# A change to a kernel

A Trainium2 kernel in raw Bass. Each change is traced through the code before it is run; then its result is given, and at the end why.

## The inputs

From the reference program:

~~~python
kernel_name = 'mk_gnn_preln_d4_gnn_r16_56ef97'
~~~

The reference program's inputs, by name, type and shape:

~~~text
x: float32 [3125, 128]
src: int32 [100000]
dst: int32 [100000]
edge_weight: float32 [100000]
L0_gnn_W_msg: float32 [2, 256, 256]
L0_gnn_b_msg: float32 [2, 256]
L0_gnn_W_ih: float32 [2, 384, 256]
L0_gnn_W_hh: float32 [2, 384, 128]
L0_gnn_b_ih: float32 [2, 384]
L0_gnn_b_hh: float32 [2, 384]
L1_gnn_W: float32 [128, 128]
L1_gnn_b: float32 [128]
L2_gnn_W_src: float32 [128, 128]
L2_gnn_b_src: float32 [128]
L2_gnn_W_dst: float32 [128, 128]
L2_gnn_b_dst: float32 [128]
L2_gnn_W_v: float32 [128, 128]
L2_gnn_b_v: float32 [128]
L3_gnn_W1: float32 [128, 128]
L3_gnn_b1: float32 [128]
L3_gnn_W_self: float32 [128, 128]
L3_gnn_W_neigh: float32 [128, 128]
L3_gnn_b_sage: float32 [128]
L3_gnn_W2: float32 [128, 128]
L3_gnn_b2: float32 [128]
~~~

## The kernel

This version passes the check below. Parts that the changes do not touch are left out, as marked.

~~~python
import concourse.bass as bass
from concourse import mybir
from contextlib import ExitStack
N = 3125
E = 100000
P = 128
F = 128
NBR = -(-N // P)
NB = 28
NG = NB // 4
TAIL = N - (NBR - 1) * P
TILE = 128
# ... lines 13 to 17 left out
EB = 7
TR = EB * P
FULL = E // TILE
# ... lines 21 to 24 left out
WIN = 256
NT = -(-E // TILE)
NW = NT // 2
NCH = 7
CW = 512
# ... lines 30 to 36 left out
NQ = NCH * len(GRP)
NTL = NCH * NBR
# ... lines 39 to 46 stand in the diff
    ctx = ExitStack()
    with ctx:
        def sb(name, shape, dt=f32):
            return ctx.enter_context(nc.sbuf_tensor(name, shape, dt))
        def sem(name):
            return ctx.enter_context(nc.semaphore(name))
        def dram(name, shape, dt=f32):
            return nc.dram_tensor(name, shape, dt).ap()
        cut_d = dram("cut_d", (TR * TILE,), bf16)
# ... lines 56 to 61 stand in the diff
        run_d = dram("run_d", (NC * CE + NB * P, F))
        run_z = run_d.rearrange("(p k e) f -> p k (e f)", p=P, e=7)
        frac_d = dram("frac_d", (NC * CE, 2 * F))
        X = sb("X", [P, NBR, F])
# ... lines 66 to 70 left out
        HT = HTx[:, 0:NB * P]
        AT = V[:, :, :].rearrange("p b c -> p (b c)")
        VT = sb("VT", [P, NB * P])
# ... lines 74 to 82 left out
        ident = sb("ident", [P, P])
        ones = sb("ones", [P, P])
        dst_i, src_i, w_t, dst_f = (VT[:, k * TR:(k + 1) * TR].rearrange("p (b e) -> p b e", e=TILE) for k in range(4))
        dst_i, src_i = dst_i.bitcast(i32), src_i.bitcast(i32)
        src_e = sb("src_e", [P, TR])
        head_e = sb("head_e", [P, TR])
        w_e = sb("w_e", [P, TR])
        prev_i = sb("prev_i", [P, EB], i32)
# ... lines 91 to 94 left out
        onesb = sb("onesb", [P, TILE], bf16)
# ... lines 96 to 104 left out
        gate_i = sb("gate_i", [1, 32], i32)
# ... lines 106 to 116 left out
        carry = HTx[0:1, 2 * TR:3 * TR + 1]
        cprev = sb("cprev", [P, EB])
        bmul = sb("bmul", [3, NBR * P])
        split3 = sb("split3", [P, NBR, F], bf16)
        iota_c = sb("iota_c", [P, CW])
# ... lines 122 to 131 stand in the diff
        ST = sb("ST", [P, 2, CE])
        OSF = sb("OSF", [P, 2, CT, 2 * F])
# ... lines 134 to 142 left out
        big = G[:, :, :, :].rearrange("p a b c -> p (a b c)")
# ... lines 144 to 153 left out
        lead = V[:, EB:2 * EB, :]
        head_t = V[:, 2 * EB:3 * EB, :]
        S_t = V[:, 3 * EB:4 * EB, :]
        m2 = M2[:, :, :, :].rearrange("p a b c -> p (a b c)")
        src_f, first_t = (m2[:, k * TR:(k + 1) * TR].rearrange("p (b e) -> p b e", e=TILE) for k in range(2))
# ... lines 159 to 169 stand in the diff
        degb = big[:, 0:NBR * P]
        dst_t, prev_t, col_t, tmp_t, sel = vf[:, 0:784], vf[:, 784:784 + 785], vf[:, 1570:1570 + 784], vf[:, 2356:2356 + 784], vf[:, 3140:3140 + P]
        pay = D01[:, :, :].rearrange("p a b -> p (a b)")[:, 0:4 * NW].rearrange("p (w k u) -> p w k u", k=2, u=2)
        mk = masks[:, :, :, :].rearrange("p a b c -> p (a b c)")
        xsp = mk[:, 0:3 * CW].rearrange("p (m k f) -> p m k f", m=3, f=F)
# ... lines 175 to 179 left out
        ring = [osf[:, 0:2048], osf[:, 2048:4096], ST[:, :, :].rearrange("p a b -> p (a b)").bitcast(bf16),
                mring[:, :, :].rearrange("p a b -> p (a b)")]
        PS = ctx.enter_context(nc.psum_tensor("PS", [P, 8, 512], f32))
# ... lines 183 to 189 left out
        prevld = sem("prevld")
        cst2 = sem("cst2")
        cst = sem("cst")
        pst = sem("pst")
        maskst = sem("maskst")
# ... lines 195 to 203 stand in the diff
        dnm = sem("dnm")
        degd = sem("degd")
# ... lines 206 to 265 left out
        filled = sem("filled")
        runz = sem("runz")
# ... lines 268 to 278 stand in the diff
        cnst = [sem(f"cnst{k}") for k in range(4)]
        cld = [sem(f"cld{k}") for k in range(4)]
# ... lines 281 to 292 left out
        BQ, B2 = 0, 384
        SZ = NBR * P * CW
# ... lines 295 to 303 stand in the diff
            for tile, name in ((src_i, "src"), (dst_i, "dst"), (w_t, "edge_weight")):
                nfull = FULL // P
                sp.dma_start(tile[:, 0:nfull, :], a[name][0:nfull * P * TILE].rearrange("(b p e) -> p b e", p=P, e=TILE)).then_inc(eld, 16)
                sp.dma_start(tile[0:FULL - nfull * P, nfull, :], a[name][nfull * P * TILE:FULL * TILE].rearrange("(p e) -> p e", e=TILE)).then_inc(eld, 16)
                sp.dma_start(tile[FULL - nfull * P:FULL - nfull * P + 1, nfull, 0:REST], a[name][FULL * TILE:E].rearrange("(o e) -> o e", o=1)).then_inc(eld, 16)
            def fill(j):
                sp.dma_start(adj_d[j * SZ:(j + 1) * SZ, :].rearrange("(p k c) u -> p k (c u)", p=P, c=CW),
                             rb[:, 0:2 * CW].unsqueeze(1).to_broadcast([P, NBR, 2 * CW])).then_inc(fsem[j], 16)
            sp.wait_ge(zeroed, 1)
            fill(ORDER[0])
# ... lines 314 to 319 stand in the diff
            sp.dma_start(cut_d.rearrange("(b p e) -> p b e", p=P, e=TILE), cut_t).then_inc(maskst, 16)
            sp.wait_ge(segm, 1)
            sp.dma_start(seg_d.rearrange("(b p e) -> p b e", p=P, e=TILE), seg_t).then_inc(segst, 16)
            sp.wait_ge(wsumd, 1)
            sp.dma_start(wsum_d.rearrange("(b p e) o -> p b (e o)", p=P, e=TILE), S_t).then_inc(wsumst, 16)
            for k in range(4):
                sp.dma_start(run_z[:, k * 29:(k + 1) * 29, :], rb[:, 0:896].unsqueeze(1).to_broadcast([P, 29, 896])).then_inc(runz, 16)
# ... lines 327 to 329 left out
            def cnt_load(q):
                j, (b0, nb) = ORDER[q // len(GRP)], GRP[q % len(GRP)]
                sp.dma_start(ring[q % 4][:, 0:nb * CW].rearrange("p (b c) -> p b c", c=CW), cnt_d[j, :, b0:b0 + nb, :]).then_inc(cld[q % 4], 16)
            def cnt_store(q):
                j, (b0, nb) = FIRST[q // len(GRP)], GRP[q % len(GRP)]
# ... lines 335 to 341 stand in the diff
                        j = FIRST[n // NBR]
                        sp.wait_ge(gdn, sp.value_load(gate_i[0:1, NSG + j:NSG + j + 1], min_val=1, max_val=NSG) if j < 6 else NSG)
# ... lines 344 to 364 left out
            def att_pass():
                sp.wait_ge(segst, 16)
                def load(h, c):
                    at = bass.ds(c * CE, CE)
                    sp.dma_start(GZ[:, h, :, :], run_d[at, :].rearrange("(k e) f -> e k f", e=TILE)).then_inc(gld[h], 16)
                    sp.dma_start(mring[:, h, :], cut_d[at].partition_broadcast(P)).then_inc(gld[h], 16)
                    sp.dma_start(sring[:, h, :], seg_d[at].partition_broadcast(P)).then_inc(gld[h], 16)
                def store(q, c):
                    sp.wait_ge(ev, c + 1)
                    sp.dma_start(frac_d[bass.ds(c * CE, CE), :].rearrange("(k e) f -> e k f", e=TILE), OSF[:, q, :, :]).then_inc(odma[q], 16)
                for h in range(R):
                    load(h, h)
                def body(i, first, last):
                    for h in range(R):
                        c = i * R + h
                        if not last:
                            sp.wait_ge(dif, c + 1)
                            load(h, c + R)
                        if not (first and h < 2):
                            store(h % 2, c - 2)
# ... lines 385 to 399 left out
            sp.wait_ge(tfg, 16 * EB)
# ... lines 401 to 410 left out
            sp.dma_start(out[0:(NBR - 1) * P, :].rearrange("(j p) f -> p j f", p=P), X[:, 0:NBR - 1, :]).then_inc(zsem, 16)
            sp.dma_start(out[(NBR - 1) * P:N, :], X[0:TAIL, NBR - 1, :]).then_inc(zsem, 16)
            sp.wait_ge(zsem, 32)
        @block.gpsimd
        def _(pool):
            pool.memset(ident[:, :], 0.0).then_inc(cst, 1)
# ... lines 417 to 419 left out
            pool.affine_select(out=nident[:, :], in_=nident[:, :], compare_op=ALU.not_equal, fill=-1.0, base=0,
                               pattern=[[-1, P]], channel_multiplier=1).then_inc(cst2, 1)
            pool.iota(nval_i[:, :], pattern=[[P, NB]], base=0, channel_multiplier=1).then_inc(cst, 1)
            pool.memset(sel, 0.0).then_inc(cst2, 1)
            pool.wait_ge(cst2, 3)
            pool.affine_select(out=sel, in_=sel, compare_op=ALU.not_equal, fill=1.0, base=1 - P,
                               pattern=[[0, P]], channel_multiplier=1).then_inc(cst2, 1)
            pool.iota(xcol_i.rearrange("p (w k) -> p w k", k=2), pattern=[[1, 392], [0, 2]], base=X0, channel_multiplier=0).then_inc(cst2, 1)
            pool.memset(tri[:, :], 1.0).then_inc(cst2, 1)
            pool.wait_ge(cst2, 6)
            pool.affine_select(out=tri[:, :], in_=tri[:, :], compare_op=ALU.is_gt, fill=0.0, base=0,
                               pattern=[[1, P]], channel_multiplier=-1).then_inc(cst2, 1)
            pool.iota(iota_c[:, :].bitcast(i32), pattern=[[1, CW]], base=0, channel_multiplier=0).then_inc(cst2, 1)
            pool.wait_ge(cst, 1)
            pool.affine_select(out=ident[:, :], in_=ident[:, :], compare_op=ALU.not_equal, fill=1.0, base=0,
# ... lines 435 to 454 stand in the diff
                pool.wait_ge(wsumst, 16)
                for j in range(NBR):
                    rows_of(wlast[:, j:j + 1], wsum_d, last_i[:, j:j + 1], wg)
            def att_pass():
                pool.wait_ge(mev, MEV_L2 + NG)
                for j in range(NBR):
                    pool.indirect_dma_start(run_d, bass.IndirectOffsetOnAxis(ap=head_i[:, j:j + 1], axis=0), V[:, j, :], None).then_inc(zsc, 16)
# ... lines 462 to 484 left out
        def _(pe):
# ... lines 486 to 501 left out
            for n, (tab, ready, b0) in enumerate(((src_f, srcd, 0), (w_t, srcd, 2), (dst_f, dstd, 4))):
                pe.wait_ge(ready, 1)
                for b in range(EB):
                    last = nc.tensor.transpose(PS[:, b0 + b // 4, (b % 4) * P:(b % 4 + 1) * P], tab[:, b, :], ident[:, :])
                last.then_inc(pst, 1)
            pe.wait_ge(cst2, 4)
# ... lines 508 to 540 stand in the diff
                if n >= 2:
                    pe.wait_ge(tre, n - 1)
# ... lines 543 to 566 left out
            for b in range(EB):
                last = nc.tensor.transpose(PS[:, 4 + b // 4, (b % 4) * P:(b % 4 + 1) * P], head_t[:, b, :], ident[:, :])
# ... lines 569 to 577 stand in the diff
                    if ci >= 2:
                        pe.wait_ge(aev0, ci - 1)
# ... lines 580 to 602 left out
                pe.wait_ge(fadd, NCH)
# ... lines 604 to 606 left out
                pe.wait_ge(aev0, NCH)
                pe.wait_ge(dgr, NCH)
# ... lines 609 to 612 left out
            def dense_pass(d, tile, after):
                f = {"n": 0}
                def fold(bank, w):
# ... lines 616 to 618 left out
                    pe.wait_ge(ohd, NCH * d + f["n"])
# ... lines 620 to 623 left out
                for ci, j in enumerate(ORDER):
                    bank = 6 if ci == 0 else 4 + ci % 2
                    if ci >= 3:
                        pe.wait_ge(aev, NCH * (d - 1) + AEV[ci - 2])
# ... lines 628 to 655 left out
            def att_pass():
# ... lines 657 to 682 left out
                def body(i, first, final):
                    for h in range(R):
                        c, q = i * R + h, h % 2
                        if not (final and h == R - 1):
                            front(i + (h + 1) // R, (h + 1) % R, c + 1, first and h < 1)
                        pe.wait_ge(gfront, GF * c + 1)
                        if q == 0:
                            pe.wait_ge(carried, i * (R // 2) + h // 2 + 1)
                        if not (first and h < 2):
                            pe.wait_ge(gback, GB * (c - 2) + GB)
                        nc.tensor.matmul(PS[:, 4 + q, :], ident[:, :], RB[:, q * CE:(q + 1) * CE], start=True, stop=False)
                        nc.tensor.matmul(PS[:, 4 + q, :], nident[:, :], RB[:, q * CE + 1:(q + 1) * CE + 1], start=False, stop=False)
                        nc.tensor.matmul(PS[:, q, :], nident[:, :], RB[:, q * CE + 1:(q + 1) * CE + 1], start=False, stop=True, skip_group_check=True)
                        nc.tensor.matmul(PS[:, 4 + q, :], identb[:, :], mring[:, h, :], start=False, stop=True).then_inc(dif, 1)
                        if not (final and h == R - 1):
                            lift(1 - q, c + 1)
                            values((h + 1) % R, c + 1, first and h < 1)
                        if not (first and h < 2):
                            turn_back(q, c - 2, first)
# ... lines 702 to 781 left out
            def scale(g):
# ... lines 783 to 805 left out
        def _(act):
            state = {"tr": 0, "mm": 0, "gr": 0}
            def take(dests):
                for d in dests:
                    n = state["tr"]
                    act.wait_ge(tr, n + 1)
                    nc.scalar.activation(d, PS[:, 4 + n % 2, 0:d.free_size()], ACT.Copy).then_inc(tre, 1)
# ... lines 813 to 819 left out
            def take_agg(d, cols, raw, after):
                raw()
                nc.scalar.activation(xcols[:, 0:NW], PS[:, 6, X0 - 6 * CW:X0 - 6 * CW + NW], ACT.Copy).then_inc(xev, 1)
                for n, ci in enumerate([1, 0, 2, 3, 4, 5, 6]):
                    j, bank = ORDER[ci], 6 if ci == 0 else 4 + ci % 2
                    act.wait_ge(acc, NCH * (d - 1) + n + 1)
                    nc.scalar.activation(cols[:, j * CW:j * CW + KB(j) * P], PS[:, bank, 0:KB(j) * P], ACT.Copy).then_inc(aev, 1)
# ... lines 827 to 831 left out
            def att_pass():
                def fifth(q, c, young):
# ... lines 834 to 836 left out
                    nc.scalar.activation(Ee[:, q, :], PS[:, q, :], ACT.Relu, scale=-0.8).then_inc(ge, 1)
# ... lines 838 to 844 left out
                def body(i, first, final):
                    for h in range(R):
                        c, q = i * R + h, h % 2
                        if not (final and h == R - 1):
                            fifth(1 - q, c + 1, first and h < 1)
                        act.wait_ge(dif, c + 1)
                        nc.scalar.activation(PS[:, 4 + q, :], PS[:, 4 + q, :], ACT.Exp)
                        if not (first and h < 2):
                            act.wait_ge(gback, GB * (c - 2) + GB)
                        nc.scalar.activation(D01[:, q, CE:2 * CE], PS[:, q, :], ACT.Exp).then_inc(gx, 1)
                        if first and h >= 2:
                            take_out(q, c - 2, None)
                        elif not first:
                            take_out(q, c - 2, i * 2 + h // 2 - 1)
# ... lines 859 to 865 left out
            for t in range(2):
# ... lines 867 to 870 left out
                act.dma_start(bmcol[:, t, :], a["L0_gnn_b_msg"][t].rearrange("(q p) -> p q", p=P), allow_slow_non_contiguous=True).then_inc(ldw, 16)
# ... lines 872 to 874 left out
            for k, n in enumerate(("L1_gnn_W", "L3_gnn_W1", "L3_gnn_W_self", "L3_gnn_W_neigh", "L3_gnn_W2")):
                act.dma_start(WD[:, k, :], a[n]).then_inc(ldw, 16)
            act.dma_start(brow[0:1, B2:B2 + P], a["L3_gnn_b2"].rearrange("(o f) -> o f", o=1)).then_inc(ldw, 16)
            act.dma_start(bcol[:, 0:1], a["L3_gnn_b1"].rearrange("(f o) -> f o", o=1)).then_inc(ldw, 16)
# ... lines 879 to 891 stand in the diff
                act.dma_start(bgate[2:3, t, 0:256], a["L0_gnn_b_hh"][t:t + 1, 0:256]).then_inc(ldb, 16)
# ... lines 893 to 910 stand in the diff
                act.wait_ge(pwt, t + 1)
                for half in range(2):
                    nc.scalar.activation(US[:, t, half, :], PS[:, 6 + half, 0:384], ACT.Copy)
# ... lines 914 to 920 stand in the diff
                    act.wait_ge(gdone, (ci + 1) * len(GRP))
                    if ci == NCH - 1:
                        nc.scalar.activation(xcols[:, 0:NW], PS[:, s, X0 - 6 * CW:X0 - 6 * CW + NW], ACT.Copy)
                        nc.scalar.activation(xdeg[:, 0:NW], PS[:, 2 + s, X0 - 6 * CW:X0 - 6 * CW + NW], ACT.Copy).then_inc(xev, 1)
                    n = slice(j * CW, j * CW + KB(j) * P)
                    nc.scalar.activation(AT[:, n], PS[:, s, 0:KB(j) * P], ACT.Copy)
                    real = min(KB(j) * P, N - j * CW)
                    nc.scalar.activation(VT[:, j * CW:j * CW + real], PS[:, 2 + s, 0:real], ACT.Copy).then_inc(aev0, 1)
                for j in range(NCH):
                    act.wait_ge(fadd, j + 1)
                    n = slice(j * CW, j * CW + KB(j) * P)
                    nc.scalar.activation(bmul[0:1, n], degb[0:1, n], ACT.Copy).then_inc(dgr, 1)
            for r in range(2):
                if r:
                    take(groups(HT))
                def gates(g):
# ... lines 937 to 942 left out
                    nc.scalar.activation(omz.rearrange("p (k c) -> p k c", c=P)[:, n, :], PS[:, n, 128:256], ACT.Sigmoid, scale=-1.0).then_inc(gact, 1)
# ... lines 944 to 966 left out
            for g in range(NG):
# ... lines 968 to 972 left out
                nc.scalar.activation(V[:, 4 * g:4 * g + n, :], PS[:, 0:n, 256:384], ACT.Copy).then_inc(mev, 1)
# ... lines 974 to 977 left out
            for g in range(NG):
                act.wait_ge(mm, state["mm"] + 1)
                nc.scalar.activation(groups(VT)[g], PS[:, 6 + g % 2, 0:KB(g) * P], ACT.Relu, bias=bcol[:, 0:1]).then_inc(mev, 1)
# ... lines 981 to 983 left out
            for g in range(NG):
                act.wait_ge(mm, state["mm"] + 1)
                nc.scalar.activation(groups(HT)[g], PS[:, 6 + g % 2, 0:KB(g) * P], ACT.Relu, bias=bcol[:, 1:2]).then_inc(mev, 1)
                state["mm"] += 1
            for g in range(NG):
                act.wait_ge(mm, state["mm"] + 1)
                nc.scalar.activation(H[:, 4 * g:4 * g + KB(g), :], PS[:, 6 + g % 2, 0:KB(g) * P].rearrange("p (k c) -> p k c", c=P), ACT.Relu).then_inc(mev, 1)
                state["mm"] += 1
        @block.vector
        def _(dve):
            chain = {"n": 0}
            def step(ins):
                chain["n"] += 1
                ins.then_inc(nstep, 1)
                dve.wait_ge(nstep, chain["n"])
# ... lines 999 to 1003 left out
            v.memset(w_t[:, :, :], 0.0).then_inc(cleared, 4)
            v.memset(RB[:, :], 0.0).then_inc(zeroed, 1)
            v.memset(bgate[:, :, :], 0.0)
            v.memset(X[:, NBR - 1:NBR, :], 0.0).then_inc(cleared, 4)
# ... lines 1008 to 1012 left out
            step(v.memset(prev_t[:, 0:1], -1.0))
            dve.wait_ge(cst2, 8)
# ... lines 1015 to 1022 stand in the diff
            dve.wait_ge(cst, 4)
# ... lines 1024 to 1037 stand in the diff
            step(v.tensor_tensor(pairs(tmp_t), pairs(dst_t), pairs(prev_t[:, 0:784])[:, :, 0:1].to_broadcast([P, 392, 2]), ALU.is_equal))
            step(v.tensor_tensor(col_t, col_t, tmp_t, ALU.mult))
            step(v.tensor_tensor(col_t, col_t, dst_t, ALU.add))
            step(v.tensor_scalar(col_t, col_t, float(PADC), None, ALU.min))
            step(v.tensor_copy(tmp_t.bitcast(i32), col_t))
# ... lines 1043 to 1050 stand in the diff
            step(v.tensor_scalar(gate_i[:, 0:NSG], gate_i[:, 0:NSG], 9, None, ALU.logical_shift_right))
            step(v.tensor_copy(gate_f[:, 0:NSG], gate_i[:, 0:NSG]))
            step(v.tensor_scalar(gate_f[:, 0:NSG], gate_f[:, 0:NSG], 2.0, float(NCH), ALU.add, ALU.min))
            step(v.tensor_copy(gate_i[:, 0:NSG], gate_f[:, 0:NSG]))
# ... lines 1055 to 1057 left out
            v.tensor_copy(gate_i[:, NSG:NSG + 6], gate_f[:, NSG:NSG + 6]).then_inc(gated, 1)
            def bc(t):
                return t[:, 0:NBR].unsqueeze(2).to_broadcast([P, NBR, F])
            def layernorm(n):
# ... lines 1062 to 1065 left out
                step(v.tensor_tensor(h, c, c, ALU.mult))
                step(v.tensor_reduce(tmpn[:, 0:NBR], h, AX.X, ALU.add))
                v.tensor_scalar(tmpn[:, 0:NBR], tmpn[:, 0:NBR], 1.0 / F, EPS, ALU.mult, ALU.add).then_inc(lnv, 1)
                dve.wait_ge(lns, n)
# ... lines 1070 to 1101 stand in the diff
            step(v.tensor_tensor(keep_t[:, :, 0], dst_f[:, :, 0], prev_f[:, :], ALU.is_equal))
            v.tensor_scalar(cut_t, keep_t, BIG, -BIG, ALU.mult, ALU.add).then_inc(cutd, 1)
            for b in range(EB):
                v.tensor_tensor_scan(P_t[:, b, :], keep_t[:, b, :], w_t[:, b, :], 0.0, ALU.mult, ALU.add)
# ... lines 1106 to 1116 left out
            v.tensor_scalar(head_t, head_t, -1.0, None, ALU.add).then_inc(segm, 1)
# ... lines 1118 to 1121 left out
            v.tensor_tensor_scan(carry[:, 1:TR + 1], tails[:, 1, :], tails[:, 0, :], 0.0, ALU.mult, ALU.add).then_inc(carryd, 1)
            dve.wait_ge(pst, 6)
            step(v.tensor_copy(cprev[:, :], PS[:, 6, 0:EB]))
            for b in range(EB):
                last = v.scalar_tensor_tensor(S_t[:, b, :], lead[:, b, :], cprev[:, b:b + 1], P_t[:, b, :], ALU.mult, ALU.add)
            last.then_inc(wsumd, 1)
            dve.wait_ge(hdld, 64)
# ... lines 1129 to 1141 left out
            def split(h, scratch):
# ... lines 1143 to 1146 left out
                dve.sem_inc(hsr, 1)
# ... lines 1148 to 1151 left out
            def split_extras(d, bank):
# ... lines 1153 to 1157 left out
                v.tensor_tensor(x[2], xcols, x[1], ALU.subtract).then_inc(xrd, 1)
            def first_pass():
# ... lines 1160 to 1164 left out
                for n in range(NCH + 1):
# ... lines 1166 to 1169 left out
                    if n >= 1:
# ... lines 1171 to 1176 left out
                        v.tensor_tensor(VT[:, c], degb[:, c], HT[:, c], ALU.mult).then_inc(fadd, 1)
# ... lines 1178 to 1217 left out
            def unzip(ci):
                for b in range(NBR):
# ... lines 1220 to 1225 left out
                    v.tensor_copy(ring[q % 4][:, (b % 4) * CW:(b % 4 + 1) * CW], pairs[:, :, 3]).then_inc(cvt, 1)
            def att_pass():
# ... lines 1228 to 1230 left out
                dve.sem_inc(gstaged, 1)
# ... lines 1232 to 1235 left out
                def heads(i, h, c):
                    dve.wait_ge(gld[h], 48 * i + 48)
                    v.tensor_tensor(HM[:, h % 2, :].rearrange("p (k e) -> p k e", e=TILE),
                                    sring[:, h, :].rearrange("p (k e) -> p k e", e=TILE),
                                    head_e[:, bass.ds(c * CT, CT)].unsqueeze(2).to_broadcast([P, CT, TILE]),
                                    ALU.is_equal).then_inc(hm, 1)
                def weighted(h, c):
# ... lines 1243 to 1245 left out
                    v.tensor_tensor(NV[:, q, :], D01[:, q, CE:2 * CE], PS[:, 6 + q, :], ALU.mult).then_inc(gback, 1)
                def denominator(h, c, young, chunk0):
# ... lines 1248 to 1252 left out
                    v.tensor_tensor_scan(DN[:, q, :], PS[:, 4 + q, :], D01[:, q, CE:2 * CE], DN[:, 1 - q, CE - 1:CE], ALU.mult, ALU.add).then_inc(gback, 1)
                def numerator(h, c):
                    q = h % 2
                    dve.wait_ge(gback, GB * c + 1)
                    v.tensor_tensor_scan(ST[:, q, :], PS[:, 4 + q, :], NV[:, q, :], ST[:, 1 - q, CE - 1:CE], ALU.mult, ALU.add).then_inc(gback, 1)
                def body(i, first, final):
                    for h in range(R):
                        c, q, hb = i * R + h, h % 2, (h - 1) % R
                        has_back = not (first and h < 1)
                        dve.wait_ge(leaky, c + 1)
                        e0 = q * CE
                        if q == 0:
                            if not (first and h == 0):
                                dve.wait_ge(dif, c)
                            v.tensor_copy(RB[:, 0:1], RB[:, 2 * CE:2 * CE + 1]).then_inc(carried, 1)
                            dve.wait_ge(carried, i * (R // 2) + h // 2 + 1)
                        v.tensor_tensor_scan(RB[:, e0 + 1:e0 + CE + 1], mring[:, h, :], PS[:, q, :], RB[:, e0:e0 + 1], ALU.add, ALU.max).then_inc(gfront, 1)
                        if has_back:
                            weighted(hb, c - 1)
                        if has_back:
                            denominator(hb, c - 1, first and h < 3, first and h < 2)
                        if not (final and h >= 2):
                            heads(i + (h + 2) // R, (h + 2) % R, c + 2)
                        if has_back:
                            numerator(hb, c - 1)
# ... lines 1278 to 1287 left out
            dve.wait_ge(h_ready, 1)
            dve.wait_ge(maskst, 16)
# ... lines 1290 to 1296 stand in the diff
                    split(H[:, 0:NBR, :], V[:, 0:NBR, :])
                    dve.wait_ge(tre, TRE_R1)
                    v.tensor_tensor(VT[:, 0:NBR * P], degb, HT[:, 0:NBR * P], ALU.mult).then_inc(vtd, 1)
                def gates(g):
# ... lines 1301 to 1307 left out
                    v.tensor_tensor(cd, cd, PS[:, 0:KB(g), 256:384], ALU.add).then_inc(gdve, 1)
# ... lines 1309 to 1312 left out
                    v.tensor_tensor(H[:, kk, :], H[:, kk, :], tn, ALU.add).then_inc(gdve, 1)
                    st["gr"] += 1
                if r == 0:
# ... lines 1316 to 1319 left out
                    dve.sem_inc(h_ready, 1)
# ... lines 1321 to 1354 left out
            def scale(g):
                n = st["inv"]
                dve.wait_ge(inv, n + 1)
                dve.wait_ge(aev, NCH * 2 + AEV[ORDER.index(g)])
                c = slice(g * 512, g * 512 + KB(g) * P)
                v.tensor_tensor(AT[:, c], AT[:, c], PS[:, n % 2, 0:KB(g) * P], ALU.mult).then_inc(scl, 1)
# ... lines 1361 to 1363 left out
            v.tensor_tensor(X[:, r_, :], X[:, r_, :], H[:, r_, :], ALU.add).then_inc(osem, 1)
# ... lines 1365 to 1389 left out
~~~

## The check

Each version is built for the chip and then run in the instruction-level simulator with its race detector on. The run must end, and the outputs must be finite and agree with the reference within bounds. A version can fail by a data race, a semaphore race, a deadlock, NaN or inf, wrong values, a read of memory that it has not written, or a refusal by the build. The simulator fills memory that was never written with NaN and refuses most reads of bytes that still belong to an earlier tile.

## Change 1, to the kernel above

~~~diff
--- before.py
+++ after.py
@@ -39,8 +39,9 @@
 ADJ = NBR * P * MC
 GW = 17
 NSG = NW // GW
-WA = 132
-KR = 4
+NP = -(-NW // 2)
+PA = 66
+PC = 512
 def build(nc, a, out):
     f32, bf16, i32 = mybir.dt.float32, mybir.dt.bfloat16, mybir.dt.int32
     ALU, ACT, AX = mybir.AluOpType, mybir.ActivationFunctionType, mybir.AxisListType
@@ -56,6 +57,7 @@
         wsum_d = dram("wsum_d", (TR * TILE, 1))
         adj_d = dram("adj_d", (ADJ + NT * TILE, 2))
         cnt_d = dram("cnt_d", (NCH, P, NBR, CW), bf16)
+        row_d = dram("row_d", (3, 2, TR * TILE), bf16)
         tab_sv = dram("tab_sv", (NBR * P, 2 * F))
         tab_d = dram("tab_d", (NBR * P, F))
         seg_d = dram("seg_d", (TR * TILE,), bf16)
@@ -122,10 +124,7 @@
         hd_i = sb("hd_i", [P, 4], i32)
         hd = sb("hd", [P, 4])
         hdj = sb("hdj", [P, NCH, 4])
-        place = sb("place", [P, NW, 2], i32)
-        kst = sb("kst", [P, KR, 2])
-        wst = sb("wst", [P, KR, 2, 4], bf16)
-        dup = sb("dup", [P, 2, 2])
+        place = sb("place", [P, NT], i32)
         tri = sb("tri", [P, P])
         G = sb("G", [P, R, CT, 2 * F])
         mring = sb("mring", [P, R, CE], bf16)
@@ -159,11 +158,13 @@
         src_n = src_e[:, :].bitcast(i32)
         halves = AH[:, :, :].bitcast(bf16)
         split1, split2 = halves[:, :, 0:F], halves[:, :, F:2 * F]
-        off_f = big[:, 0:NT]
-        spare = big[:, 784:784 + NT]
-        wsp = big[:, 1568:1568 + 2 * NT].bitcast(bf16).rearrange("p (t c) -> p t c", c=4)
-        eqs = big[:, 3136:3136 + 512].bitcast(bf16).rearrange("p (s k e) -> p s k e", s=2, k=2)
-        eqt = big[:, 3648:3648 + 256].bitcast(bf16).rearrange("p (s k e) -> p s k e", s=2, k=2)
+        off_f = big[:, 0:TR]
+        noff = big[:, TR:2 * TR]
+        junk = big[:, 2 * TR:2 * TR + 3 * WIN].bitcast(bf16).rearrange("p (s k c) -> p s k c", s=2, k=3)
+        wrow = big[:, 2560:2560 + 2 * PC].rearrange("p (s c) -> p s c", s=2)
+        apart = big[:, 3584:3584 + 2 * WIN].rearrange("p (s c) -> p s c", s=2)
+        pieces = HT[:, 0:3 * TR].bitcast(bf16).rearrange("p (m k c) -> p m k c", m=3, k=2)
+        rest = HT[:, 3 * TR:4 * TR]
         adj = big[:, 0:4 * 2 * CW].rearrange("p (s c u) -> p s c u", s=4, u=2)
         resid = big[:, 0:NBR * F].rearrange("p (b f) -> p b f", f=F)
         onehot = m2.bitcast(bf16).rearrange("p (s k c) -> p s k c", s=2, c=CW)
@@ -195,9 +196,16 @@
         gated = sem("gated")
         fsem = [sem(f"fsem{j}") for j in range(NCH)]
         opened = sem("opened")
-        sgr = [sem(f"sgr{k}") for k in range(2)]
+        sgr = [[sem(f"sgr{h}{k}") for k in range(2)] for h in range(2)]
         gdn = sem("gdn")
-        kstd = sem("kstd")
+        rowt = sem("rowt")
+        rowsd = sem("rowsd")
+        rowst = sem("rowst")
+        rld = [sem(f"rld{k}") for k in range(4)]
+        wcopy = sem("wcopy")
+        far = sem("far")
+        counted = sem("counted")
+        summed = sem("summed")
         fold0 = sem("fold0")
         fadd = sem("fadd")
         dgr = sem("dgr")
@@ -268,11 +276,6 @@
         hdld = sem("hdld")
         prep2 = sem("prep2")
         keyed = sem("keyed")
-        eqd = sem("eqd")
-        ddm = sem("ddm")
-        payd = sem("payd")
-        dupd = sem("dupd")
-        spr = sem("spr")
         tld = [sem(f"tld{k}") for k in range(4)]
         cvt = sem("cvt")
         tdone = sem("tdone")
@@ -295,9 +298,6 @@
         adj_v = adj_d[0:ADJ, :].rearrange("(j r c) u -> j r c u", j=NCH, c=CW)
         def KB(g):
             return min(4, NBR - 4 * g)
-        def over(start, stop, body):
-            for w0 in range(start, stop, KR):
-                body(w0, min(KR, stop - w0), w0 + KR < stop)
         @block.sync
         def _(sp):
             sp.wait_ge(cleared, 4)
@@ -314,6 +314,14 @@
             for k, j in enumerate(ORDER):
                 if k + 1 < NCH:
                     fill(ORDER[k + 1])
+                if k + 2 == NCH:
+                    ends = a["dst"][0:(NW - 1) * WIN].rearrange("(w e) -> w e", e=WIN)
+                    for i, (p0, w0, n) in enumerate(((1, 0, 127), (0, 127, 128), (0, 255, 128), (0, 383, NW - 1 - 383))):
+                        sp.dma_start(hd_i[p0:p0 + n, i:i + 1], ends[w0:w0 + n, WIN - 1:WIN], allow_slow_non_contiguous=True).then_inc(hdld, 16)
+                    ends = a["dst"][0:FULL * TILE].rearrange("(t e) -> t e", e=TILE)
+                    sp.dma_start(prev_i[1:P, 0:1], ends[0:P - 1, TILE - 1:TILE], allow_slow_non_contiguous=True).then_inc(prevld, 16)
+                    sp.dma_start(prev_i[:, 1:EB - 1], ends[P - 1:(EB - 1) * P - 1, TILE - 1:TILE].rearrange("(b p) o -> p (b o)", p=P), allow_slow_non_contiguous=True).then_inc(prevld, 16)
+                    sp.dma_start(prev_i[0:FULL - (EB - 1) * P + 1, EB - 1:EB], ends[(EB - 1) * P - 1:FULL, TILE - 1:TILE], allow_slow_non_contiguous=True).then_inc(prevld, 16)
                 sp.wait_ge(fsem[j], 16)
                 sp.sem_inc(filled, 1)
             sp.wait_ge(cutd, 1)
@@ -335,7 +343,8 @@
                 sp.wait_ge(cvt, (q // len(GRP)) * NBR + b0 + nb)
                 sp.dma_start(cnt_d[j, :, b0:b0 + nb, :], ring[q % 4][:, 0:nb * CW].rearrange("p (b c) -> p b c", c=CW)).then_inc(cnst[q % 4], 16)
             def unzip_pass():
-                sp.wait_ge(payd, NW)
+                sp.wait_ge(summed, NW)
+                sp.wait_ge(counted, NP)
                 q = 0
                 for n in range(NTL):
                     if n % NBR == 0:
@@ -435,20 +444,29 @@
                                pattern=[[-1, P]], channel_multiplier=1).then_inc(cst, 1)
             def rows_of(dest, table, idx, done):
                 pool.indirect_dma_start(dest, None, table, bass.IndirectOffsetOnAxis(ap=idx, axis=0)).then_inc(done, 16)
-            pool.iota(spare.bitcast(i32), pattern=[[TILE, NT]], base=ADJ, channel_multiplier=1).then_inc(spr, 1)
             def scatter():
+                def issue(k, g, w):
+                    pool.indirect_dma_start(adj_d, bass.IndirectOffsetOnAxis(ap=place[:, 2 * w + k:2 * w + k + 1], axis=0), pay[:, w, k, :], None).then_inc(sgr[k][g % 2], 16)
+                def landed(k, g):
+                    pool.wait_ge(sgr[k][g % 2], 16 * GW * (g // 2 + 1))
                 pool.wait_ge(gated, 1)
-                for g in range(NSG):
-                    pool.wait_ge(filled, pool.value_load(gate_i[0:1, g:g + 1], min_val=1, max_val=NCH))
-                    pool.sem_inc(opened, 1)
-                    for w in range(g * GW, (g + 1) * GW):
-                        pool.wait_ge(payd, w + 1)
-                        for k in range(2):
-                            pool.indirect_dma_start(adj_d, bass.IndirectOffsetOnAxis(ap=place[:, w, k:k + 1], axis=0), pay[:, w, k, :], None).then_inc(sgr[g % 2], 16)
+                for g in range(NSG + 1):
+                    if g < NSG:
+                        pool.wait_ge(filled, pool.value_load(gate_i[0:1, g:g + 1], min_val=1, max_val=NCH))
+                        pool.sem_inc(opened, 1)
+                        for w in range(g * GW, (g + 1) * GW):
+                            if w % 2 == 0 or w == g * GW:
+                                pool.wait_ge(summed, min(w // 2 * 2 + 2, NW))
+                                pool.wait_ge(counted, w // 2 + 1)
+                            issue(0, g, w)
                     if g >= 1:
-                        pool.wait_ge(sgr[(g - 1) % 2], 16 * 2 * GW * ((g - 1) // 2 + 1))
+                        landed(0, g - 1)
+                        for w in range((g - 1) * GW, g * GW):
+                            issue(1, g - 1, w)
+                    if g >= 2:
+                        landed(1, g - 2)
                         pool.sem_inc(gdn, 1)
-                pool.wait_ge(sgr[(NSG - 1) % 2], 16 * 2 * GW * ((NSG - 1) // 2 + 1))
+                landed(1, NSG - 1)
                 pool.sem_inc(gdn, 1)
             def last_sums():
                 pool.wait_ge(lasts, 1)
@@ -508,33 +526,21 @@
             pe.wait_ge(prep2, 1)
             nc.tensor.matmul(PS[:, 6, 0:512], sel, dst_t[:, 0:512], start=True, stop=True)
             nc.tensor.matmul(PS[:, 7, 0:272], sel, dst_t[:, 512:784], start=True, stop=True).then_inc(pst, 1)
+            pe.wait_ge(prep2, 2)
+            for b in range(EB):
+                last = nc.tensor.transpose(PS[:, 4 + b // 4, (b % 4) * P:(b % 4 + 1) * P], off_f[:, b * P:(b + 1) * P], ident[:, :])
+            last.then_inc(rowt, 1)
             def merge(start, stop):
-                def keys(w, r):
-                    pe.wait_ge(kstd, w + 1)
-                    if not (isinstance(w, int) and w < 2):
-                        pe.wait_ge(eqd, w - 1)
+                for j in range(start, stop):
+                    g, s = j // 2, j % 2
+                    if s == 0:
+                        pe.wait_ge(rld[g % 4], 16 * (g // 4 + 1))
+                    if j >= 2:
+                        pe.wait_ge(summed, 2 * j - 2)
                     for k in range(2):
-                        last = nc.tensor.matmul(PS[:, r % 2, k * P:(k + 1) * P], kst[:, r, k:k + 1].to_broadcast([P, P]), ident[:, :], start=True, stop=True)
+                        last = nc.tensor.matmul(PS[:, 2 * k + s, :], onesb[0:3, :], ring[g % 4][0:3, (2 * k + s) * PC:(2 * k + s + 1) * PC], start=True, stop=True)
                     last.then_inc(keyed, 1)
-                def sums(w, r):
-                    s = r % 2
-                    pe.wait_ge(eqd, w + 1)
-                    if not (isinstance(w, int) and w < 2):
-                        pe.wait_ge(payd, w - 1)
-                    for k in range(2):
-                        for m in range(2):
-                            nc.tensor.matmul(PS[:, 2 + s, k * 4:(k + 1) * 4], eqs[:, s, m, k * P:(k + 1) * P], wst[:, r, m, :], start=m == 0, stop=m == 1)
-                    nc.tensor.matmul(PS[:, 2 + s, 8:9], eqt[:, s, 0, :], wst[:, r, 0, 3:4], start=True, stop=True)
-                    nc.tensor.matmul(PS[:, 2 + s, 9:10], eqs[:, s, 0, P:2 * P], wst[:, r, 0, 3:4], start=True, stop=False)
-                    nc.tensor.matmul(PS[:, 2 + s, 9:10], eqt[:, s, 1, :], wst[:, r, 0, 3:4], start=False, stop=True).then_inc(ddm, 1)
-                def body(w0, count, follow):
-                    for r in range(count):
-                        if follow or r + 1 < count:
-                            keys(w0 + r + 1, (r + 1) % KR)
-                        sums(w0 + r, r)
-                keys(start, 0)
-                over(start, stop, body)
-            merge(0, WA)
+            merge(0, PA)
             pe.wait_ge(ldw, 16 * 23)
             for g in range(8):
                 n = state["tr"]
@@ -569,9 +575,10 @@
             last.then_inc(pst, 1)
             pe.wait_ge(hsr, 1)
             turn_nodes(lambda b: H[:, b, :])
-            merge(WA, NW)
+            merge(PA, NP)
             def first_pass():
-                pe.wait_ge(payd, NW)
+                pe.wait_ge(summed, NW)
+                pe.wait_ge(counted, NP)
                 pe.wait_ge(tre, state["tr"])
                 for ci in range(NCH):
                     s = ci % 2
@@ -879,13 +886,6 @@
             act.dma_start(bcol[:, 1:2], a["L3_gnn_b_sage"].rearrange("(f o) -> f o", o=1)).then_inc(ldw, 16)
             act.dma_start(b1bc[:, :], a["L1_gnn_b"].partition_broadcast(P)).then_inc(ldw, 16)
             act.wait_ge(cleared, 4)
-            ends = a["dst"][0:(NW - 1) * WIN].rearrange("(w e) -> w e", e=WIN)
-            for k, (p0, w0, n) in enumerate(((1, 0, 127), (0, 127, 128), (0, 255, 128), (0, 383, NW - 1 - 383))):
-                act.dma_start(hd_i[p0:p0 + n, k:k + 1], ends[w0:w0 + n, WIN - 1:WIN], allow_slow_non_contiguous=True).then_inc(hdld, 16)
-            ends = a["dst"][0:FULL * TILE].rearrange("(t e) -> t e", e=TILE)
-            act.dma_start(prev_i[1:P, 0:1], ends[0:P - 1, TILE - 1:TILE], allow_slow_non_contiguous=True).then_inc(prevld, 16)
-            act.dma_start(prev_i[:, 1:EB - 1], ends[P - 1:(EB - 1) * P - 1, TILE - 1:TILE].rearrange("(b p) o -> p (b o)", p=P), allow_slow_non_contiguous=True).then_inc(prevld, 16)
-            act.dma_start(prev_i[0:FULL - (EB - 1) * P + 1, EB - 1:EB], ends[(EB - 1) * P - 1:FULL, TILE - 1:TILE], allow_slow_non_contiguous=True).then_inc(prevld, 16)
             act.wait_ge(cleared, 8)
             for t in range(2):
                 act.dma_start(bgate[1:2, t, 0:384], a["L0_gnn_b_ih"][t:t + 1, :]).then_inc(ldb, 16)
@@ -893,18 +893,33 @@
                 act.dma_start(bgate[2:3, t, 384:512], a["L0_gnn_b_hh"][t:t + 1, 256:384]).then_inc(ldb, 16)
             act.dma_start(X[:, 0:NBR - 1, :], a["x"][0:(NBR - 1) * P, :].rearrange("(j p) f -> p j f", p=P)).then_inc(xld, 16)
             act.dma_start(X[0:TAIL, NBR - 1, :], a["x"][(NBR - 1) * P:N, :]).then_inc(xld, 16)
+            def row_load(g):
+                act.dma_start(ring[g % 4][0:3, :].rearrange("m (k c) -> m k c", k=2), row_d[:, :, g * 2 * PC:(g + 1) * 2 * PC]).then_inc(rld[g % 4], 16)
             def merge(start, stop):
-                def stage(w, r):
-                    if not (isinstance(w, int) and w < KR):
-                        act.wait_ge(payd, w - KR + 1)
-                    nc.scalar.activation(kst[:, r, :], off_f[:, bass.ds(2 * w, 2)], ACT.Copy)
-                    nc.scalar.activation(wst[:, r, :, :], wsp[:, bass.ds(2 * w, 2), :], ACT.Copy).then_inc(kstd, 1)
-                def body(w0, count, follow):
-                    for r in range(count):
-                        stage(w0 + r, r)
-                over(start, stop, body)
-            act.wait_ge(prep2, 2)
-            merge(0, WA)
+                for j in range(start, stop):
+                    s, ws = j % 2, range(2 * j, min(2 * j + 2, NW))
+                    act.wait_ge(keyed, j + 1)
+                    if j >= 2:
+                        act.wait_ge(summed, 2 * j - 2)
+                    nc.scalar.activation(wrow[:, s, :], PS[:, 2 + s, :], ACT.Copy).then_inc(wcopy, 1)
+                    if j >= 1:
+                        act.wait_ge(counted, j)
+                    for w in ws:
+                        nc.scalar.activation(apart[:, w % 2, :], PS[:, s, w % 2 * WIN:(w % 2 + 1) * WIN], ACT.Abs, bias=noff[:, 2 * w:2 * w + 1]).then_inc(far, 1)
+                    for w in ws:
+                        act.wait_ge(far, w + 1)
+                        last = nc.scalar.activation(apart[:, w % 2, :], apart[:, w % 2, :], ACT.Relu, bias=1.0, scale=-1.0, accum_out=pay[:, w, 0, 1:2])
+                    last.then_inc(counted, 1)
+                    if s == 1 and j // 2 + 4 < -(-NP // 2):
+                        row_load(j // 2 + 4)
+            act.wait_ge(rowsd, 1)
+            for m in range(3):
+                for k in range(2):
+                    act.dma_start(row_d[m, k, :].rearrange("(b p e) -> p b e", p=P, e=TILE), pieces[:, m, k, :].rearrange("p (b e) -> p b e", e=TILE)).then_inc(rowst, 16)
+            act.wait_ge(rowst, 96)
+            for g in range(4):
+                row_load(g)
+            merge(0, PA)
             take([wt[:, g * 512:min((g + 1) * 512, NWB * P)] for g in range(8)])
             act.wait_ge(ldb, 96)
             for t in range(2):
@@ -914,7 +929,7 @@
                 nc.scalar.activation(bgate[0:1, t, 0:384], PS[0:1, 4, 0:384], ACT.Copy).then_inc(cg, 1)
             ln_sqrt(1)
             take(groups(HT))
-            merge(WA, NW)
+            merge(PA, NP)
             def first_pass():
                 for ci, j in enumerate(FIRST):
                     s = ci % 2
@@ -1015,8 +1030,6 @@
             step(v.tensor_copy(iota_c[:, :], iota_c[:, :].bitcast(i32)))
             step(v.tensor_copy(col_t, xcol_i))
             step(v.tensor_copy(nval[:, :], nval_i[:, :]))
-            dve.wait_ge(spr, 1)
-            step(v.tensor_copy(spare, spare.bitcast(i32)))
             dve.wait_ge(eld, 16 * 9)
             v.tensor_copy(dst_f[:, :, :], dst_i[:, :, :]).then_inc(dstd, 1)
             v.tensor_copy(src_f, src_i[:, :, :]).then_inc(srcd, 1)
@@ -1024,14 +1037,13 @@
             dve.wait_ge(pst, 3)
             pv = PS[:, :, :].rearrange("p b c -> p (b c)")
             v.tensor_copy(dst_t, pv[:, 2048:2048 + 784]).then_inc(prep2, 1)
-            v.tensor_copy(src_e[:, :], pv[:, 0:TR])
-            step(v.tensor_copy(w_e[:, :], pv[:, 1024:1024 + TR]))
+            step(v.tensor_copy(src_e[:, :], pv[:, 0:TR]))
             step(v.tensor_tensor(col_t, col_t, dst_t, ALU.subtract))
-            step(v.tensor_copy(wsp[:, :, 0], w_e[:, 0:NT]))
-            step(v.tensor_tensor(w_e[:, 0:NT], w_e[:, 0:NT], wsp[:, :, 0], ALU.subtract))
-            step(v.tensor_copy(wsp[:, :, 1], w_e[:, 0:NT]))
-            v.tensor_tensor(wsp[:, :, 2], w_e[:, 0:NT], wsp[:, :, 1], ALU.subtract)
-            v.memset(wsp[:, :, 3], 1.0)
+            def parts(k, x):
+                step(v.tensor_copy(pieces[:, 0, k, :], x))
+                step(v.tensor_tensor(rest, x, pieces[:, 0, k, :], ALU.subtract))
+                step(v.tensor_copy(pieces[:, 1, k, :], rest))
+                return v.tensor_tensor(pieces[:, 2, k, :], rest, pieces[:, 1, k, :], ALU.subtract)
             dve.wait_ge(pst, 4)
             step(v.tensor_copy(prev_t[:, 1:785], pv[:, 3072:3072 + 784]))
             pairs = lambda t: t.rearrange("p (w k) -> p w k", k=2)
@@ -1043,8 +1055,14 @@
             step(v.tensor_scalar(tmp_t.bitcast(i32), tmp_t.bitcast(i32), 9, None, ALU.logical_shift_right))
             step(v.tensor_copy(tmp_t, tmp_t.bitcast(i32)))
             step(v.scalar_tensor_tensor(col_t, tmp_t, float((NBR * P - 1) * CW), col_t, ALU.mult, ALU.add))
-            step(v.scalar_tensor_tensor(off_f, src_e[:, 0:NT], float(CW), col_t[:, 0:NT], ALU.mult, ALU.add))
-            v.tensor_tensor(spare, spare, off_f, ALU.subtract).then_inc(prep2, 1)
+            v.memset(off_f[:, NT:TR], 0.0)
+            step(v.scalar_tensor_tensor(off_f[:, 0:NT], src_e[:, 0:NT], float(CW), col_t[:, 0:NT], ALU.mult, ALU.add))
+            dve.sem_inc(prep2, 1)
+            step(v.tensor_copy(place[:, :], off_f[:, 0:NT]))
+            step(v.tensor_scalar(noff, off_f, -1.0, None, ALU.mult))
+            step(parts(1, w_t.rearrange("p b e -> p (b e)")))
+            dve.wait_ge(rowt, 1)
+            parts(0, pv[:, 2048:2048 + TR]).then_inc(rowsd, 1)
             firsts = dst_t[0:1, 0:2 * GW * NSG].rearrange("p (g t) -> p g t", t=2 * GW)[:, :, 0]
             lasts_t = prev_t[0:1, 1:1 + 2 * GW * NSG].rearrange("p (g t) -> p g t", t=2 * GW)[:, :, 2 * GW - 1]
             step(v.tensor_copy(gate_i[:, 0:NSG], lasts_t))
@@ -1070,32 +1088,19 @@
                 step(v.reciprocal(rstd[:, 0:NBR], rstd[:, 0:NBR]))
                 v.scalar_tensor_tensor(h, c, 0.0, bc(rstd), ALU.max, ALU.mult).then_inc(h_ready, 1)
             def merge(start, stop):
-                def equal(w, r):
-                    s = r % 2
-                    dve.wait_ge(keyed, w + 1)
-                    if not (isinstance(w, int) and w < 2):
-                        dve.wait_ge(ddm, w - 1)
-                    for m in range(2):
-                        v.scalar_tensor_tensor(eqt[:, s, m, :], PS[:, s, m * P:(m + 1) * P], kst[:, r, m:m + 1], tri[:, :], ALU.is_equal, ALU.mult)
-                        last = v.tensor_scalar(eqs[:, s, m, :], PS[:, s, 0:WIN], kst[:, r, m:m + 1], None, ALU.is_equal)
-                    last.then_inc(eqd, 1)
-                def payload(w, r):
-                    s = r % 2
-                    dve.wait_ge(ddm, w + 1)
-                    sums = PS[:, 2 + s, 0:8].rearrange("p (k c) -> p k c", c=4)
-                    v.scalar_tensor_tensor(dup[:, s, :], PS[:, 2 + s, 8:10], 1.0, spare[:, bass.ds(2 * w, 2)], ALU.min, ALU.mult).then_inc(dupd, 1)
-                    v.tensor_reduce(pay[:, bass.ds(w, 1), :, 0].rearrange("p w k -> p (w k)"), sums[:, :, 0:3], AX.X, ALU.add)
-                    v.tensor_copy(pay[:, bass.ds(w, 1), :, 1].rearrange("p w k -> p (w k)"), sums[:, :, 3])
-                    dve.wait_ge(dupd, w + 1)
-                    v.tensor_tensor(place[:, bass.ds(w, 1), :].rearrange("p w k -> p (w k)"), dup[:, s, :], kst[:, r, :], ALU.add).then_inc(payd, 1)
-                def body(w0, count, follow):
-                    for r in range(count):
-                        if follow or r + 1 < count:
-                            equal(w0 + r + 1, (r + 1) % KR)
-                        payload(w0 + r, r)
-                equal(start, 0)
-                over(start, stop, body)
-            merge(0, WA)
+                for j in range(start, stop):
+                    s = j % 2
+                    dve.wait_ge(keyed, j + 1)
+                    dve.wait_ge(wcopy, j + 1)
+                    dve.wait_ge(far, min(2 * j + 2, NW))
+                    for w in range(2 * j, min(2 * j + 2, NW)):
+                        c = slice(w % 2 * WIN, (w % 2 + 1) * WIN)
+                        if w >= 2:
+                            dve.wait_ge(summed, w - 1)
+                        for k in range(2):
+                            v.scalar_tensor_tensor(junk[:, w % 2, k, :], PS[:, s, c], off_f[:, 2 * w + k:2 * w + k + 1], wrow[:, s, c], ALU.is_equal, ALU.mult, accum_out=pay[:, w, k, 0:1])
+                        v.tensor_scalar(junk[:, w % 2, 2, :], PS[:, s, c], off_f[:, 2 * w + 1:2 * w + 2], 0.0, ALU.is_equal, ALU.add, accum_out=pay[:, w, 1, 1:2]).then_inc(summed, 1)
+            merge(0, PA)
             dve.wait_ge(prevld, 48)
             step(v.tensor_copy(prev_f[:, :], prev_i[:, :]))
             v.tensor_tensor(keep_t[:, :, 1:TILE], dst_f[:, :, 1:TILE], dst_f[:, :, 0:TILE - 1], ALU.is_equal)
@@ -1290,7 +1295,7 @@
             dve.wait_ge(segst, 16)
             dve.wait_ge(wsumst, 16)
             split(H[:, 0:NBR, :], V[:, 0:NBR, :])
-            merge(WA, NW)
+            merge(PA, NP)
             for r in range(2):
                 if r:
                     dve.wait_ge(h_ready, 2)
~~~

### Trace

1. The diff, in order.
 - Constants: NP = 196, PA = 66 and PC = 512 replace WA and KR. NW = 391, NT = 782, TR = 896.
 - DRAM: `row_d` (3, 2, 114688) bf16 is new.
 - SBUF: `place` becomes [P, NT]; `kst`, `wst` and `dup` go.
 - Views: `off_f`, `noff`, `junk`, `wrow`, `apart` lie in `big`; `pieces` and `rest` lie in HT.
 - Semaphores: `sgr` becomes 2x2. `rowt`, `rowsd`, `rowst`, `rld`, `wcopy`, `far`, `counted`, `summed` are new; `kstd`, `eqd`, `ddm`, `payd`, `dupd`, `spr` go, and so does `over`.
 - Sync: the `hd_i` and `prev_i` loads move here from the scalar queue. The unzip waits on `summed` and `counted`.
 - Pool: the `spare` iota goes; the scatter is split into k=0 and k=1 phases.
 - PE: seven transposes of `off_f` into banks 4 and 5; merge fills banks 0 to 3.
 - Scalar: row store, row loads, and a merge with Abs and Relu.
 - Vector: `parts`, and a merge with three accumulating instructions per window.

2. Do the views fit? `big` flattens G and, by the other uses, has 4096 words. `off_f` is 0..896, `noff` ends at 1792, `junk` at 2560 (768 words = 1536 bf16 = 2·3·256), `wrow` at 3584, `apart` at 4096. They are disjoint. `pieces` takes 2688 words = 5376 bf16 = 3·2·896, and `rest` runs 2688..3584, the end of HT (28·128). Each ring slot is 2048 bf16, which is 2·1024. All agree.

3. Is the row layout right? `off_f[e, b*128+p]` belongs to edge (b·128+p)·128+e. PE transposes each block into `PS[:, 4 + b // 4, ...]`, giving `pv[p, 2048 + b*128 + e]`, which `parts(0, pv[:, 2048:2048 + TR])` reads. The store uses `"(b p e) -> p b e"`, so `row_d` is in edge order. Columns 782 to 895 of `off_f` are zeroed before PE reads them, and `w_t` was cleared. Group 97 reads up to 98·1024 = 100352 of 114688, all stored. No unwritten byte is reached.

4. Are the transposes ordered? Banks 4 and 5 held dst, copied out by `v.tensor_copy(dst_t, ...)` before the second increment of `prep2`. PE waits `prep2` at 2, the vector engine then waits `rowt`. `dve.sem_inc(prep2, 1)` follows a `step`, which waits for the producer, so the increment is not an early signal. For that step the vector engine needs `pst` at 4, which PE raises before its `prep2` wait. There is no cycle.

5. `rest` is shared by both `parts` calls. `step(parts(1, ...))` waits for the final subtraction, so the second call cannot overwrite `rest` early. Three bf16 pieces carry 24 bits; offsets below ADJ = 3200·MC rows stay exact as fp32 integers when the three-row ones matmul adds them.

6. Row traffic. The scalar engine waits `rowsd`, issues six stores, waits `rowst` at 96, then issues four loads. Each `rld[g % 4]` has one load in flight: group 4 is issued after pair 1, when `act.wait_ge(keyed, j + 1)` has passed and PE has finished both pairs of group 0. PE at g=4 waits 32. The last issue is group 97 from j = 187. This closes, including the full-16 rule that the Trainium skill's DMA page sets for completion.

7. PSUM banks, pair j=0: PE writes banks 0 and 2; `keyed`=1. The scalar engine copies bank 2 to `wrow`, then two Abs read bank 0, `far`=2. The vector engine waits `wcopy` 1 and `far` 2, so it reads bank 0 only after the scalar engine has left it. Pair 1 uses banks 1 and 3. At j=2 PE waits `summed` 2, which stands behind `far` 2 and `wcopy` 1. Middle, j=66, after the split: PE waits 130, the windows of pair 64. Last, j=195: `ws` is [390], the vector engine waits `far` 391, and `summed` ends at 391 = NW. `counted` ends at 196 = NP. The Trainium skill's PSUM page makes two engines in one bank and quadrant an error even for two reads; `far` is what keeps them apart.

8. SBUF reuse in the merge. `wrow[s]` is rewritten after `summed` 2j-2, so pair j-2 has been read. `apart` is rewritten after `counted` j, and each Relu waits `far` w+1 for its Abs. `junk[w % 2]` waits `summed` w-1. The count column `pay[:, w, 0, 1:2]` is written by the scalar engine and the other three by the vector engine, all different words.

9. Operand legality. Each vector instruction has one PSUM tensor input; `wrow` and the [P,1] `off_f` scalar are in SBUF, both from partition 0. Accumulators are fp32. The ones matmul has K=3, M=128, N=512: one bank. `noff` is a [P,1] bias. The Trainium skill allows bias as an immediate, so `bias=1.0` is acceptable. `onesb` is written in lines left out.

10. Are values right? For integers, relu(1-|d|) is 1 only at d=0, so the scalar column is the same count as `is_equal` summed. Duplicate edges in one window now all carry the full sum and count to one address. The skill's DMA page says one writer's data stays when an index repeats in one DMA. Do the writers differ? Same offset means the same mask over the same 256 columns in the same order, so the payloads are equal. Between k=0 and k=1 the order is enforced by `landed(0, g - 1)` before `issue(1, g - 1, w)`. Between windows, the col/xcol construction replaces a column shared with the preceding window, so `issue(0, g)` beside `issue(1, g-1)` meets different addresses.

11. Scatter counts. For g=0 seventeen k=0 DMAs go to `sgr[0][0]`; at iteration 1 the wait is 272. At iteration 2 the same semaphore is used again, after that wait. `(1, 0)` is issued at iteration 1 and awaited at 2, before `(1, 2)` at 3. At iteration 23, `(1, 22)` is issued and `(1, 21)` awaited; the tail awaits `(1, 22)`. `gdn` rises 22 times plus once: 23 = NSG. For k=1, `pay` was already covered by the k=0 waits on `summed` and `counted`.

12. Moved loads. Sync waits `cleared` 4 at its head, the same threshold the scalar queue had. At k=5 it issues four `hdld` and three `prevld` loads: 64 and 48, matching the waits. The fill loop awaits only DMAs after `zeroed`, so the vector engine's later wait cannot lock.

13. Lifetimes between the two merges: ring slots keep groups 33 to 36 (PA = 66), so rows 0 to 2 of OSF, ST and mring must be untouched there. The placement of `cut_t`, `seg_t`, `P_t` and `wt` is in left-out lines. No printed line writes those rings in that interval. HT is overwritten by `take(groups(HT))` and by `carry` only after loads that follow `rowst` 96. First-pass banks wait `summed` NW and `counted` NP.

14. No printed line gives a failure. The riskiest new access is the shared read of bank s by the scalar and vector engines, closed by `dve.wait_ge(far, min(2 * j + 2, NW))`; next come the repeated scatter indices, closed by equal payloads and `landed(0, g - 1)`. What remains is the unseen aliasing of the ring. The forecast is a pass.

Verdict before the run: it passes the check (chance of passing: 76 in 100).

### Result

The version passed the check.

## Why change 1 passed

A near version failed with a data race:

~~~text
PsumBankConflict: PSUM bank conflict (core 0): DVE READ(PS) and the earlier Activation READ(PS) both use PSUM bank 0, partitions 0-31, and nothing orders them: the earlier instruction is Activation instruction #44 and engine DVE is only synchronized with Activation instructions through #42.
Prior Instruction I-12558 : ACT Activation out=[dt.float32@G_set+3328:[[4096, 128], [1, 256]]] in=[dt.float32@PS_set+256:[[4096, 128], [1, 256]], dt.float32@G_set+898:[[4096, 128], [1, 1]], 1, 0] func=ActivationFunctionType.Abs  update:S[far]++1
[cut]
~~~

From that version to this one (the hunks that bear on the fault; 6 others are left out):

~~~diff
--- before.py
+++ after.py
@@ -1092,10 +1093,12 @@
                     dve.wait_ge(keyed, j + 1)
                     dve.wait_ge(wcopy, j + 1)
+                    dve.wait_ge(far, min(2 * j + 2, NW))
                     for w in range(2 * j, min(2 * j + 2, NW)):
                         c = slice(w % 2 * WIN, (w % 2 + 1) * WIN)
+                        if w >= 2:
+                            dve.wait_ge(summed, w - 1)
                         for k in range(2):
-                            v.scalar_tensor_tensor(junk[:, k, :], PS[:, s, c], off_f[:, 2 * w + k:2 * w + k + 1], wrow[:, s, c], ALU.is_equal, ALU.mult, accum_out=pay[:, w, k, 0:1])
-                        last = v.tensor_scalar(junk[:, 0, :], PS[:, s, c], off_f[:, 2 * w + 1:2 * w + 2], 0.0, ALU.is_equal, ALU.add, accum_out=pay[:, w, 1, 1:2])
-                    last.then_inc(summed, 1)
+                            v.scalar_tensor_tensor(junk[:, w % 2, k, :], PS[:, s, c], off_f[:, 2 * w + k:2 * w + k + 1], wrow[:, s, c], ALU.is_equal, ALU.mult, accum_out=pay[:, w, k, 0:1])
+                        v.tensor_scalar(junk[:, w % 2, 2, :], PS[:, s, c], off_f[:, 2 * w + 1:2 * w + 2], 0.0, ALU.is_equal, ALU.add, accum_out=pay[:, w, 1, 1:2]).then_inc(summed, 1)
             merge(0, PA)
             dve.wait_ge(prevld, 48)
~~~

The weak place is bank 0. In pair 0 PE writes offsets there, the scalar engine reads them with two `ACT.Abs` instructions, and the vector engine reads the same bank with `scalar_tensor_tensor` and `tensor_scalar`.

`dve.wait_ge(keyed, j + 1)` orders the vector engine only after PE. `dve.wait_ge(wcopy, j + 1)` orders it only after the Copy of bank 2, which the scalar engine issues before either Abs. The added `dve.wait_ge(far, min(2 * j + 2, NW))` covers both Abs: it waits for 2 at j = 0 and 391 at j = 195.

The near version lacks that line. Its message names an Abs whose input starts at PS column 256 and whose bias sits at `G_set+898`. With `noff` starting at 896, that is 2w = 2, so window 1, the second Abs of pair 0. DVE was synchronized only through Activation #42, likely the Copy that increments `wcopy`; #44 was still open.

The rule comes from both the message and the skill's PSUM page: two engines may not access one bank and quadrant at once, even when both only read. The skill page measures the error on trn2; no chip run of this kernel is shown.

The trace in hindsight. Step 7 decided it, naming `far` as what keeps the two readers apart, and the near version's message confirms that reason. The recounts agree: 17·16 = 272 in step 11, 2·66 − 2 = 130 in step 7, j = 187 and group 97 in step 6, and 22 + 1 = 23 for `gdn`.

Step 9's "Accumulators are fp32" rests on the left-out declaration of `D01`, and its `onesb` contents on left-out writes. Step 13 rests on left-out placements of `cut_t`, `seg_t`, `P_t` and `wt`; it also does not follow `off_f` and `noff` in `big` across the gap between the two merges. The pass settles these doubts for the simulator.

To carry over. When a change lets two engines read one PSUM bank, check that the second is ordered behind the first engine's last read of that bank, for example by a wait on a semaphore incremented by that read or by a later compute instruction of the first engine; a wait on an earlier copy from another bank does not cover it.
